# A change to a kernel

A Trainium2 kernel in Tile. Each change is traced through the code before it is run; then its result is given, and at the end why.

## The inputs

From the reference program:

~~~python
kernel_name = 'mk_sandwich_d1_jaxref_r4_856e08'
~~~

The reference program's inputs, by name, type and shape:

~~~text
L0_attn_hidden_states: float32 [4, 1024, 512]
L0_attn_W_in: float32 [512, 2048]
L0_attn_b_in: float32 [2048]
L0_attn_conv_w: float32 [4, 1024]
L0_attn_conv_b: float32 [1024]
L0_attn_W_x: float32 [1024, 160]
L0_attn_W_dt: float32 [128, 1024]
L0_attn_b_dt: float32 [1024]
L0_attn_W_out: float32 [1024, 512]
L0_attn_b_out: float32 [512]
L0_attn_a_log: float32 [1024, 16]
L0_attn_d_param: float32 [1024]
L0_ffn_SU_ug: float32 [512]
L0_ffn_SU_dp: float32 [2048]
L0_ffn_Wscale_ug: float32 [4096]
L0_ffn_Wscale_dp: float32 [512]
L0_ffn_W_up: float32 [2048, 512]
L0_ffn_W_gate: float32 [2048, 512]
L0_ffn_W_down: float32 [512, 2048]
~~~

## The kernel

This version passes the check below.

~~~python
from contextlib import ExitStack
import concourse.bass as bass
import concourse.tile as tile
from concourse import mybir
from concourse.masks import make_identity
from concourse._compat import with_exitstack
F32 = mybir.dt.float32
BF16 = mybir.dt.bfloat16
F16 = mybir.dt.float16
I32 = mybir.dt.int32
AF = mybir.ActivationFunctionType
ALU = mybir.AluOpType
AX = mybir.AxisListType
ACT = mybir.EngineType.Activation
DVE, POOL, PE = mybir.EngineType.DVE, mybir.EngineType.Pool, mybir.EngineType.PE
PSUM = bass.MemoryType.PSUM
DRAM = bass.MemoryType.DRAM
P = 128
NB, L, D = 4, 1024, 512
T = NB * L
DI, NS, DTR, KC = 1024, 16, 128, 4
FF = 2048
EPS = 1e-5
KD = D // P
ND = DI // P
NM = ND // 2
NF = FF // P
TC = 256
NTC = L // TC
NCH = T // TC
NJ = TC // P
DB = 64
GN = 4
NG = NS // GN
SLOTS = ND * NG
POOL_BLOCKS = (0, 2, 4, 6)
PARTS = ((0, 0), (0, 1), (1, 0))
XS = 2.0 ** 11
TOP = 2.0 ** 14
C_BIN = 0
C_CW = C_BIN + 2 * ND
C_CB = C_CW + KC * ND
C_BDT = C_CB + ND
C_DP = C_BDT + ND
C_SUU = C_DP + ND
C_SUD = C_SUU + KD
C_WS = C_SUD + NF
C_WSD = C_WS + 2 * NF
C_END = C_WSD + KD
def flat(ap):
    return ap.rearrange("p a b -> p (a b)")
@with_exitstack
def block_kernel(
    ctx: ExitStack,
    tc: tile.TileContext,
    x, w_in, w_x, w_dt, w_out, a_log, b_out, cols_in,
    w_down, w_up_t, w_gate_t, w_down_t, ws_dp, h128, out,
):
    nc = tc.nc
    cp = ctx.enter_context(tc.tile_pool(name="consts", bufs=1))
    sb = ctx.enter_context(tc.tile_pool(name="work", bufs=2))
    ps = ctx.enter_context(tc.tile_pool(name="mm", bufs=4, space=PSUM))
    ps_da = ctx.enter_context(tc.tile_pool(name="da", bufs=1, space=PSUM))
    ps_du = ctx.enter_context(tc.tile_pool(name="du", bufs=1, space=PSUM))
    ps_y = ctx.enter_context(tc.tile_pool(name="yt", bufs=1, space=PSUM))
    bcp = ctx.enter_context(tc.tile_pool(name="bc", bufs=1))
    fp = ctx.enter_context(tc.tile_pool(name="ffn", bufs=2))
    pr = ctx.enter_context(tc.tile_pool(name="prep", bufs=3))
    dr = ctx.enter_context(tc.tile_pool(name="scratch", bufs=1, space=DRAM))
    ident = cp.tile([P, P], F32, name="ident")
    make_identity(nc, ident)
    ones = cp.tile([P, P], F32, name="ones")
    nc.gpsimd.memset(ones, 1.0)
    mhalf = cp.tile([P, 2], F32, name="mhalf")
    nc.gpsimd.memset(mhalf, -0.5)
    cols = cp.tile([P, C_END], F32, name="cols")
    w_x_sb = cp.tile([P, ND, DTR + 2 * NS], F32, name="w_x_sb")
    w_dt_sb = cp.tile([P, DI], F32, name="w_dt_sb")
    a_sb = cp.tile([P, ND, NS], F32, name="a_sb")
    state = cp.tile([P, ND, NS], F32, name="state")
    halo = cp.tile([P, ND, KC - 1], F32, name="halo")
    b_out_sb = cp.tile([P, D], F32, name="b_out_sb")
    half = cp.tile([P, (KC + 1) * ND], F32, name="half")
    bgh = cp.tile([P, ND], F32, name="bgh")
    das = [ps_da.tile([P, 2, TC], F32, name=f"da_{q}") for q in range(2)]
    for t in das:
        nc.vector.memset(t[:, :, 0:1], 0.0)
    sc = cp.tile([P, 8], F32, name="sc")
    tf = cp.tile([P, NF], F32, name="tf")
    cf = cp.tile([P, NF], F32, name="cf")
    INV_H, INV_G, INV_G2, INV_D, INV_D2 = range(5)
    win_d = [dr.tile([P, 2, KD, 2 * P], F16, name=f"win_{m}", tag=f"win_{m}") for m in range(2 * NM)]
    ug_d = [dr.tile([P, 2, 2, 2, 2, P], F16, name=f"ug_{f}", tag=f"ug_{f}") for f in range(NF)]
    dn_d = [dr.tile([P, D // DB, 2, 2, DB], F16, name=f"dn_{q}", tag=f"dn_{q}") for q in range(NF // 2)]
    def col(at, i):
        return cols[:, at + i : at + i + 1]
    def mm(name):
        return ps.tile([P, 2, TC], F32, tag="mm", name=name)
    live = {}
    def across(src, n, name, before=False):
        pt = ps_y.tile([P, P], F32, tag="yt", name=f"{name}_t") if before else flat(mm(f"{name}_t"))[:, 0:P]
        nc.tensor.transpose(pt, src, ident)
        top = sb.tile([P, 1], F32, tag="top", name=f"{name}_top")
        nc.vector.tensor_reduce(top, pt, AX.X, ALU.max)
        dg = sb.tile([P, P], F32, tag="dg", name=f"{name}_dg", bufs=1)
        nc.vector.tensor_scalar(dg, ident, top, None, ALU.mult)
        pb = ps_du.tile([P, P], F32, tag="du", name=f"{name}_b") if before else flat(mm(f"{name}_b"))[:, 0:P]
        nc.tensor.matmul(pb, lhsT=ones, rhs=dg, start=True, stop=True)
        got = cp.tile([P, n], F32, name=f"{name}_got")
        nc.vector.tensor_copy(got, pb[:, 0:n])
        return got
    def power(dst, src):
        nc.vector.tensor_scalar(dst, src, 2.0 ** -60, None, ALU.max)
        nc.vector.tensor_scalar(dst.bitcast(I32), dst.bitcast(I32), 0x7F800000, None, ALU.bitwise_and)
    def ln_stats(src, name, scale):
        mv = sb.tile([P, NJ, 2], F32, tag="mv", name=f"mv_{name}", bufs=4)
        for j in range(NJ):
            st = sb.tile([P, 6], F32, tag="st", name=f"st_{name}_{j}", bufs=4)
            nc.vector.bn_stats(st, src[j])
            nc.vector.bn_aggr(mv[:, j, :], st)
        rs = sb.tile([P, NJ], F32, tag="rs", name=f"rs_{name}", bufs=4)
        nc.vector.tensor_scalar(rs, mv[:, :, 1], EPS, scale ** -2, ALU.add, ALU.mult)
        nc.gpsimd.tensor_tensor(rs, rs, mhalf, ALU.pow)
        return mv, rs
    def normalised(dst, src, mv, rs, j):
        nc.vector.tensor_scalar(dst, src, mv[:, j, 0:1], rs[:, j : j + 1], ALU.subtract, ALU.mult)
    def to_parts(dst, xn, j, name, whole=None):
        pt = ps.tile([P, KD, P], F32, tag="mm", name=f"pt_{name}_{j}")
        for k in range(KD):
            nc.tensor.transpose(pt[:, k, :], xn[:, k * P : (k + 1) * P], ident)
        at = slice(j * P, (j + 1) * P)
        if whole is not None:
            nc.scalar.copy(whole[:, :, at], pt)
        nc.scalar.copy(dst[:, 0, :, at], pt)
        nc.vector.tensor_tensor(dst[:, 1, :, at], pt, dst[:, 0, :, at], ALU.subtract)
    def load_x(c):
        for j in range(NJ):
            t = sb.tile([P, D], F32, tag="x", name=f"x_{c}_{j}")
            o = c * TC + j * P
            nc.sync.dma_start(t, x[o : o + P, :])
            live["x", c, j] = t
    def ln1(c):
        xs = [live.pop(("x", c, j)) for j in range(NJ)]
        mv, rs = ln_stats(xs, f"a{c}", XS)
        for j in range(NJ):
            xn = sb.tile([P, D], F32, tag="xn", name=f"xn_{c}_{j}")
            normalised(xn, xs[j], mv, rs, j)
            live["xn", c, j] = xn
    def ln1_parts(c, j):
        if c == 0 and j == 0:
            live["whole"] = sb.tile([P, KD, TC], F32, tag="sp_e", name="whole", bufs=1)
        if j == 0:
            live["xT", c] = sb.tile([P, 2, KD, TC], F16, tag="xT", name=f"xT_{c}")
        to_parts(live["xT", c], live.pop(("xn", c, j)), j, f"a{c}", live["whole"] if c == 0 else None)
    def stream(src, name):
        t = sb.tile(list(src.shape), src.dtype, tag="ring", name=name, bufs=5)
        nc.sync.dma_start(t, src)
        return t
    def in_proj(c, m, wt):
        pp = mm(f"pp_{c}_{m}")
        xT = live["xT", c]
        for i in range(2):
            n = 0
            for k in range(KD):
                for a, b in PARTS:
                    nc.tensor.matmul(
                        pp[:, i, :],
                        lhsT=wt[:, a, k, i * P : (i + 1) * P],
                        rhs=xT[:, b, k, :],
                        start=(n == 0),
                        stop=(n == KD * len(PARTS) - 1),
                    )
                    n += 1
        return pp
    def hidden(c, m):
        live["pp", c, m] = in_proj(c, m, stream(win_d[m], f"wh_{c}_{m}"))
    def hidden_whole(m):
        pp = live["pp", 0, m] = mm(f"pp_0_{m}")
        for i in range(2):
            for k in range(KD):
                nc.tensor.matmul(
                    pp[:, i, :], lhsT=wf[m][:, k, i * P : (i + 1) * P], rhs=live["whole"][:, k, :],
                    start=(k == 0), stop=(k == KD - 1),
                )
    def conv(c, m):
        pp = live["pp", c, m]
        pre = sb.tile([P, 2, TC + KC - 1], F32, tag="pre", name=f"pre_{c}_{m}")
        ds = slice(2 * m, 2 * m + 2)
        if c % NTC == 0:
            nc.gpsimd.memset(pre[:, :, 0 : KC - 1], 0.0)
        else:
            nc.gpsimd.tensor_copy(pre[:, :, 0 : KC - 1], halo[:, ds, :])
        for i in range(2):
            d = 2 * m + i
            nc.scalar.activation(
                pre[:, i, KC - 1 :], pp[:, i, :], AF.Identity, bias=col(C_BIN, d),
                scale=sc[:, INV_H : INV_H + 1] if c else 1.0 / XS,
            )
        for i in range(2):
            d = 2 * m + i
            nc.scalar.activation(
                pp[:, i, :], pre[:, i, 0:TC], AF.Identity,
                bias=half[:, KC * ND + d : KC * ND + d + 1], scale=half[:, d : d + 1],
            )
        for i in range(2):
            d = 2 * m + i
            for k in range(1, KC):
                nc.vector.scalar_tensor_tensor(
                    pp[:, i, :], pre[:, i, k : k + TC], half[:, k * ND + d : k * ND + d + 1], pp[:, i, :],
                    ALU.mult, ALU.add,
                )
        if c % NTC != NTC - 1:
            nc.gpsimd.tensor_copy(halo[:, ds, :], pre[:, :, TC:])
    def conv_silu(c, m):
        pp = live.pop(("pp", c, m))
        th = sb.tile([P, 2, TC], F32, tag="th", name=f"th_{c}_{m}")
        nc.scalar.activation(th, pp, AF.Tanh)
        u = sb.tile([P, 2, TC], F32, tag="u", name=f"u_{c}_{m}", bufs=6)
        nc.vector.scalar_tensor_tensor(u, th, 1.0, pp, ALU.add, ALU.mult)
        live["u", c, m] = u
    def gate(c, m):
        live["pg", c, m] = in_proj(c, NM + m, stream(win_d[NM + m], f"wg_{c}_{m}"))
    def gate_silu(c, m):
        pp = live.pop(("pg", c, m))
        g = sb.tile([P, 2, TC], F32, tag="g", name=f"g_{c}_{m}")
        for i in range(2):
            d = 2 * m + i
            by = dict(bias=bgh[:, d : d + 1], scale=sc[:, INV_G : INV_G + 1])
            nc.scalar.activation(g[:, i, :], pp[:, i, :], AF.Tanh, **by)
            nc.scalar.activation(pp[:, i, :], pp[:, i, :], AF.Identity, **by)
        nc.vector.scalar_tensor_tensor(g, g, 1.0, pp, ALU.add, ALU.mult)
        live["g", c, m] = g
    def x_proj(c):
        pp = mm(f"px_{c}")
        pb = mm(f"pxb_{c}") if c == 0 else pp
        def product(dst, cs, d):
            nc.tensor.matmul(
                dst, lhsT=w_x_sb[:, d, cs], rhs=live["u", c, d // 2][:, d % 2, :], start=(d == 0), stop=(d == ND - 1)
            )
        for d in range(ND):
            product(pb[0 : 2 * NS, 1, :], slice(DTR, DTR + 2 * NS), d)
            if c == 0:
                product(pp[:, 0, :], slice(0, DTR), d)
        if c:
            for d in range(ND):
                product(pp[:, 0, :], slice(0, DTR), d)
        live["px", c] = pp, pb
    def x_split(c):
        pp, pb = live.pop(("px", c))
        dt_in = sb.tile([P, TC], F32, tag="dtin", name=f"dtin_{c}")
        bc = sb.tile([2 * NS, TC], F32, tag="bc", name=f"bc_{c}")
        nc.scalar.copy(bc, pb[0 : 2 * NS, 1, :])
        nc.scalar.copy(dt_in, pp[:, 0, :])
        bcd = dr.tile([2 * NS, TC], F32, tag="bcd", name=f"bcd_{c}", bufs=2)
        nc.sync.dma_start(bcd, bc)
        live["dtin", c], live["bcd", c] = dt_in, bcd
    def spread(c, g):
        for i, what in enumerate("bc"):
            t = bcp.tile([P, GN, TC], F32, tag=f"{what}{g}", name=f"{what}{g}_{c}", bufs=1)
            n = i * NS + g * GN
            nc.sync.dma_start(
                flat(t),
                live["bcd", c][n : n + GN, :].rearrange("(o n) t -> o (n t)", o=1).to_broadcast([P, GN * TC]),
            )
            live[what, c, g] = t
    def delta_mm(c, m):
        pp = mm(f"pd_{c}_{m}")
        for i in range(2):
            d = 2 * m + i
            nc.tensor.matmul(
                pp[:, i, :], lhsT=w_dt_sb[:, d * P : (d + 1) * P], rhs=live["dtin", c], start=True, stop=True
            )
        live["pd", c, m] = pp
    def delta_in(c, m):
        if m % 2 == 0:
            live["dl", c, m // 2] = sb.tile([P, 4, TC], F32, tag="dl", name=f"dl_{c}_{m // 2}", bufs=3)
        dl, pp = live["dl", c, m // 2], live.pop(("pd", c, m))
        for i in range(2):
            nc.scalar.activation(dl[:, 2 * (m % 2) + i, :], pp[:, i, :], AF.Identity, bias=col(C_BDT, 2 * m + i))
    def softplus(c, m, n):
        dl = live["dl", c, m // 2][:, 2 * (m % 2) : 2 * (m % 2) + 2 * n, :]
        e = sb.tile([P, 2 * n, TC], F32, tag="sp_e", name=f"sp_e_{c}_{m}", bufs=1)
        w = sb.tile([P, 2 * n, TC], F32, tag="sp_w", name=f"sp_w_{c}_{m}", bufs=1)
        nc.scalar.activation(e, dl, AF.Abs)
        nc.scalar.activation(e, e, AF.Exp, scale=-1.0)
        nc.scalar.activation(w, e, AF.Ln, bias=1.0)
        nc.vector.scalar_tensor_tensor(dl, dl, 0.0, w, ALU.max, ALU.add)
        nc.vector.tensor_scalar(w, e, 1.0, 1.0, ALU.add, ALU.subtract)
        nc.gpsimd.tensor_tensor(e, e, w, ALU.subtract)
        nc.gpsimd.tensor_tensor(dl, dl, e, ALU.add)
    def delta(c, q):
        softplus(c, 2 * q, 2)
        if c % NTC:
            first_step(c, q)
    def first_step(c, q):
        if q == 0:
            live["a0", c] = sb.tile([P, ND, NS], F32, tag="a0", name=f"a0_{c}")
        dl, ds = live["dl", c, q], slice(4 * q, 4 * q + 4)
        a0 = live["a0", c][:, ds, :]
        nc.vector.tensor_tensor(a0, dl[:, :, 0:1].to_broadcast([P, 4, NS]), a_sb[:, ds, :], ALU.mult)
        nc.scalar.activation(a0, a0, AF.Exp)
    def scan(c, d, g):
        first, last = c % NTC == 0, c % NTC == NTC - 1
        m, i = d // 2, d % 2
        dl = live["dl", c, d // 4][:, d % 4, :]
        if g == 0 and i == 0:
            du = ps_du.tile([P, 2, TC], F32, tag="du", name=f"du_{c}_{m}")
            nc.vector.tensor_tensor(
                du, live["dl", c, d // 4][:, d % 4 : d % 4 + 2, :], live["u", c, m], ALU.mult
            )
            live["du", c, m] = du
        du = live["du", c, m][:, i, :]
        h = sb.tile([P, GN, TC], F32, tag="h", name=f"h_{c}_{d}_{g}", bufs=4)
        nc.vector.tensor_tensor(h, du.unsqueeze(1).to_broadcast([P, GN, TC]), live["b", c, g], ALU.mult)
        if not first:
            a0 = live["a0", c]
            if g == 0:
                nc.vector.tensor_tensor(a0[:, d, :], a0[:, d, :], state[:, d, :], ALU.mult)
            nc.vector.tensor_tensor(h[:, :, 0], h[:, :, 0], a0[:, d, g * GN : (g + 1) * GN], ALU.add)
        for q in range(GN // 2):
            da = das[q]
            for r in range(2):
                n = g * GN + 2 * q + r
                nc.scalar.activation(da[:, r, 1:], dl[:, 1:], AF.Exp, scale=a_sb[:, d, n : n + 1])
            hq = flat(h[:, 2 * q : 2 * q + 2, :])
            nc.vector.tensor_tensor_scan(hq, flat(da), hq, 0.0, ALU.mult, ALU.add)
        if not last:
            nc.gpsimd.tensor_copy(state[:, d, g * GN : (g + 1) * GN], h[:, :, TC - 1])
        nc.gpsimd.tensor_tensor(h, h, live["c", c, g], ALU.mult)
        if g == 0:
            live["yt", c, d] = ps_y.tile([P, NJ, P], F32, tag="yt", name=f"yt_{c}_{d}")
        yt = live["yt", c, d]
        for n in range(GN):
            for j in range(NJ):
                nc.tensor.matmul(
                    yt[:, j, :],
                    lhsT=h[:, n, j * P : (j + 1) * P],
                    rhs=ident,
                    is_transpose=True,
                    start=(g == 0 and n == 0 and j == 0),
                    stop=(g == NG - 1 and n == GN - 1 and j == NJ - 1),
                )
    def y_take(c, d):
        m, i = d // 2, d % 2
        if i == 0:
            live["ys", c, m] = sb.tile([P, 2, NJ, P], F32, tag="ys", name=f"ys_{c}_{m}", bufs=1)
        nc.scalar.copy(live["ys", c, m][:, i], live.pop(("yt", c, d)))
    def y_back(c, m):
        ys = live.pop(("ys", c, m))
        pb = mm(f"pb_{c}_{m}")
        for i in range(2):
            for j in range(NJ):
                nc.tensor.transpose(pb[:, i, j * P : (j + 1) * P], ys[:, i, j, :], ident)
        live["pb", c, m] = pb
    def y_end(c, m):
        pb, u, g = live.pop(("pb", c, m)), live["u", c, m], live.pop(("g", c, m))
        y = sb.tile([P, 2, TC], F32, tag="y", name=f"y_{c}_{m}", bufs=4)
        for i in range(2):
            nc.vector.scalar_tensor_tensor(
                y[:, i, :], u[:, i, :], col(C_DP, 2 * m + i), pb[:, i, :], ALU.mult, ALU.add
            )
        nc.gpsimd.tensor_tensor(y, y, g, ALU.mult)
        live["y", c, m] = y
    def out_proj(c, m):
        if m == 0:
            live["po", c] = [ps.tile([P, D], F32, tag="mm", name=f"po_{c}_{j}") for j in range(NJ)]
        wt = stream(w_out[2 * m * P : (2 * m + 2) * P, :].rearrange("(i p) o -> p i o", p=P), f"wo_{c}_{m}")
        for j in range(NJ):
            for i in range(2):
                nc.tensor.matmul(
                    live["po", c][j],
                    lhsT=live["y", c, m][:, i, j * P : (j + 1) * P],
                    rhs=wt[:, i, :],
                    start=(m == 0 and i == 0),
                    stop=(m == NM - 1 and i == 1),
                )
    def out_norm(c):
        po = live.pop(("po", c))
        for j in range(NJ):
            xr = sb.tile([P, D], F32, tag="xr", name=f"xr_{c}_{j}")
            o = c * TC + j * P
            nc.sync.dma_start(xr, x[o : o + P, :])
            live["xr", c, j] = xr
        os = []
        for j in range(NJ):
            o = sb.tile([P, D], F32, tag="o", name=f"o_{c}_{j}")
            nc.vector.tensor_tensor(o, po[j], b_out_sb, ALU.add)
            os.append(o)
        mv, rs = ln_stats(os, f"b{c}", 1.0)
        for j in range(NJ):
            normalised(os[j], os[j], mv, rs, j)
            x1 = sb.tile([P, D], F32, tag="x1", name=f"x1_{c}_{j}", bufs=4)
            nc.gpsimd.tensor_tensor(x1, os[j], live.pop(("xr", c, j)), ALU.add)
            live["x1", c, j] = x1
    def ln2(c):
        xs = [live["x1", c, j] for j in range(NJ)]
        mv, rs = ln_stats(xs, f"c{c}", XS)
        for j in range(NJ):
            xn = sb.tile([P, D], F32, tag="xn", name=f"xm_{c}_{j}")
            normalised(xn, xs[j], mv, rs, j)
            live["xm", c, j] = xn
    def ln2_parts(c, j):
        if j == 0:
            live["zT", c] = fp.tile([P, 2, KD, TC], F16, tag="zT", name=f"zT_{c}", bufs=1)
        to_parts(live["zT", c], live.pop(("xm", c, j)), j, f"c{c}")
    def inner(c, f):
        wt = stream(ug_d[f].rearrange("p g k a l o -> p g (k a l o)"), f"wu_{c}_{f}")
        wt = wt.rearrange("p g (k a l o) -> p g k a l o", k=2, a=2, l=2)
        pp = mm(f"pf_{c}_{f}")
        zT = live["zT", c]
        for w in range(2):
            n = 0
            for k in range(KD):
                for a, b in PARTS:
                    nc.tensor.matmul(
                        pp[:, w, :], lhsT=wt[:, w, k // 2, a, k % 2, :], rhs=zT[:, b, k, :],
                        start=(n == 0), stop=(n == KD * len(PARTS) - 1),
                    )
                    n += 1
        live["pf", c, f] = pp
    def inner_act(c, f):
        if f == 0:
            live["hp", c] = fp.tile([P, NF, 2, TC], F16, tag="hp", name=f"hp_{c}", bufs=1)
        if f % 2 == 0:
            live["hf", c] = fp.tile([P, 2, TC], F32, tag="hf", name=f"hf_{c}_{f}", bufs=2)
        pp, hf = live.pop(("pf", c, f)), live["hf", c]
        th = fp.tile([P, TC], F32, tag="ft", name=f"ft_{c}_{f}", bufs=3)
        nc.scalar.activation(th, pp[:, 0, :], AF.Tanh, scale=tf[:, f : f + 1])
        nc.vector.scalar_tensor_tensor(th, th, 1.0, pp[:, 0, :], ALU.add, ALU.mult)
        nc.vector.scalar_tensor_tensor(hf[:, f % 2, :], pp[:, 1, :], cf[:, f : f + 1], th, ALU.mult, ALU.mult)
    def inner_parts(c, f):
        hp, hf = live["hp", c], live.pop(("hf", c))
        at = slice(f - 1, f + 1)
        nc.scalar.copy(hp[:, at, 0, :], hf)
        nc.gpsimd.tensor_tensor(hp[:, at, 1, :], hf, hp[:, at, 0, :], ALU.subtract)
    def down(c, q):
        if q == 0:
            live["pq", c] = [ps.tile([P, D], F32, tag="mm", name=f"pq_{c}_{j}") for j in range(NJ)]
        wt = stream(dn_d[q].rearrange("p b f a o -> p b (f a o)"), f"wd_{c}_{q}")
        wt = wt.rearrange("p b (f a o) -> p b f a o", f=2, a=2)
        hp = live["hp", c]
        for j in range(NJ):
            for i in range(2):
                for a, b in PARTS:
                    nc.tensor.matmul(
                        live["pq", c][j],
                        lhsT=hp[:, 2 * q + i, b, j * P : (j + 1) * P],
                        rhs=wt[:, :, i, a, :],
                        start=(q == 0 and i == 0 and (a, b) == PARTS[0]),
                        stop=(q == NF // 2 - 1 and i == 1 and (a, b) == PARTS[-1]),
                    )
    def down_end(c):
        pq = live.pop(("pq", c))
        mv = sb.tile([P, NJ, 2], F32, tag="mv", name=f"mv_d{c}", bufs=4)
        for j in range(NJ):
            st = sb.tile([P, 6], F32, tag="st", name=f"st_d{c}_{j}", bufs=4)
            nc.vector.bn_stats(st, pq[j])
            nc.vector.bn_aggr(mv[:, j, :], st)
        rs = sb.tile([P, NJ], F32, tag="rs", name=f"rs_d{c}", bufs=4)
        nc.vector.tensor_scalar(rs, mv[:, :, 1], sc[:, INV_D2 : INV_D2 + 1], EPS, ALU.mult, ALU.add)
        nc.gpsimd.tensor_tensor(rs, rs, mhalf, ALU.pow)
        nc.vector.tensor_scalar(rs, rs, sc[:, INV_D : INV_D + 1], None, ALU.mult)
        for j in range(NJ):
            o = sb.tile([P, D], F32, tag="o", name=f"e_{c}_{j}")
            normalised(o, pq[j], mv, rs, j)
            nc.gpsimd.tensor_tensor(o, o, live.pop(("x1", c, j)), ALU.add)
            at = c * TC + j * P
            nc.sync.dma_start(out[at : at + P, :], o)
    load_x(0)
    nc.scalar.dma_start(cols, cols_in)
    wh = fp.tile([P, NM, KD, 2 * P], F32, tag="hp", name="wh", bufs=1)
    wf = [wh[:, m] for m in range(NM)]
    wf += [bcp.tile([P, KD, 2 * P], F32, tag=t, name=f"wf_{t}") for t in ("b2", "c2", "b3", "c3")]
    for m in range(NM):
        nc.sync.dma_start(wf[m], w_in[m])
    nc.sync.dma_start(w_x_sb, w_x)
    nc.sync.dma_start(w_dt_sb, w_dt)
    nc.sync.dma_start(a_sb, a_log)
    for m in range(NM, 2 * NM):
        nc.sync.dma_start(wf[m], w_in[m])
    with tc.manual_schedule(engines={ACT, DVE, POOL, PE}):
        nc.vector.tensor_scalar(half, cols[:, C_CW : C_CW + (KC + 1) * ND], 0.5, None, ALU.mult)
        ln1(0)
        for j in range(NJ):
            ln1_parts(0, j)
        for m in range(NM):
            hidden_whole(m)
            conv(0, m)
            if m > 0:
                conv_silu(0, m - 1)
        conv_silu(0, NM - 1)
        nc.scalar.activation(a_sb, a_sb, AF.Exp)
        x_proj(0)
        x_split(0)
        for g in range(2):
            spread(0, g)
        delta_mm(0, 0)
        delta_in(0, 0)
        softplus(0, 0, 1)
        nc.vector.tensor_scalar(a_sb, a_sb, -1.0, None, ALU.mult)
    for m in range(1, NM):
        delta_mm(0, m)
        delta_in(0, m)
    softplus(0, 1, 1)
    softplus(0, 2, 2)
    src = pr.tile([P, P], F32, tag="mx", name="wm", bufs=1)
    nc.gpsimd.memset(src, 0.0)
    for m in range(2 * NM):
        nc.vector.tensor_reduce(src[:, m : m + 1], flat(wf[m]), AX.X, ALU.max, apply_absolute_value=True)
    nc.vector.tensor_reduce(src[:, 8:9], cols[:, C_SUU : C_SUU + KD], AX.X, ALU.max, apply_absolute_value=True)
    got = across(src, 9, "wi", True)
    top = pr.tile([P, 2], F32, name="wtop", bufs=1)
    nc.vector.tensor_reduce(top, got[:, 0:8].rearrange("p (a b) -> p a b", a=2), AX.X, ALU.max)
    power(top, top)
    nc.vector.tensor_scalar(sc[:, INV_H : INV_H + 1], top[:, 0:1], 1.0 / (TOP * XS), None, ALU.mult)
    nc.vector.tensor_scalar(sc[:, INV_G : INV_G + 1], top[:, 1:2], 0.5 / (TOP * XS), None, ALU.mult)
    nc.vector.tensor_scalar(top, top, 1.0 / TOP, None, ALU.mult)
    nc.vector.reciprocal(top, top)
    su2 = pr.tile([P, 1], F32, name="su2", bufs=1)
    nc.vector.tensor_tensor(su2, got[:, 8:9], got[:, 8:9], ALU.mult)
    nc.vector.tensor_scalar(bgh, cols[:, C_BIN + ND : C_BIN + 2 * ND], 0.5, None, ALU.mult)
    for m in (4, 6, 5, 7, 0, 1, 2, 3):
        t = sb.tile([P, 2, KD, 2 * P], F16, tag="ring", name=f"wi_{m}", bufs=5)
        s = top[:, m // NM : m // NM + 1]
        nc.scalar.activation(t[:, 0], wf[m], AF.Copy, scale=s)
        nc.vector.scalar_tensor_tensor(t[:, 1], wf[m], s, t[:, 0], ALU.mult, ALU.subtract)
        nc.sync.dma_start(win_d[m], t)
    for g in range(2, NG):
        spread(0, g)
    nc.sync.dma_start(b_out_sb, b_out.to_broadcast([P, D]))
    load_x(1)
    dsq = pr.tile([P, KD, 4], F32, name="dsq", bufs=1)
    h_sb = pr.tile([P, P], F32, name="h_sb", bufs=1)
    nh_sb = pr.tile([P, P], F32, name="nh_sb", bufs=1)
    ones16 = pr.tile([P, P], BF16, name="ones16", bufs=1)
    pws = pr.tile([P, 2, NF // 2], F32, name="pws", bufs=1)
    rf = pr.tile([P, NF], F32, name="rf", bufs=1)
    pf = pr.tile([P, NF], F32, name="pf", bufs=1)
    ph = pr.tile([P, KD], F32, name="ph", bufs=1)
    nc.gpsimd.memset(ph, 0.5)
    nc.gpsimd.memset(ones16, 1.0)
    nc.sync.dma_start(h_sb, h128)
    nc.vector.tensor_scalar(nh_sb, h_sb, -1.0, None, ALU.mult)
    def norms_down(m, q):
        t = pr.tile([P, 2, D], F32, tag="pa", name=f"ntd_{m}_{q}")
        nc.sync.dma_start(
            t, w_down[m * P : (m + 1) * P, 2 * q * D : (2 * q + 2) * D].rearrange("p (i h) -> p i h", i=2)
        )
        for i in range(2):
            nc.scalar.activation(t[:, i, :], t[:, i, :], AF.Square, accum_out=dsq[:, m, 2 * q + i : 2 * q + i + 1])
    def scales_inner():
        t = pr.tile([P, P], F32, tag="mx", name="stop", bufs=1)
        nc.gpsimd.memset(t, 0.0)
        def pairs(ap):
            return ap.rearrange("p (b i) -> p b i", i=2)
        def spread2(w):
            return pws[:, w, :].unsqueeze(2).to_broadcast([P, NF // 2, 2])
        ws_u, ws_g = cols[:, C_WS : C_WS + NF], cols[:, C_WS + NF : C_WS + 2 * NF]
        nc.vector.tensor_tensor(pairs(tf), pairs(ws_g), spread2(1), ALU.mult)
        nc.vector.tensor_tensor(pairs(cf), pairs(ws_u), spread2(0), ALU.mult)
        nc.vector.tensor_tensor(cf, cf, tf, ALU.mult)
        nc.vector.scalar_tensor_tensor(pf, cf, -1.0, cf, ALU.mult, ALU.max)
        power(pf, pf)
        nc.vector.tensor_tensor(rf, pf, cols[:, C_SUD : C_SUD + NF], ALU.mult)
        nc.vector.tensor_reduce(t[:, 0:1], rf, AX.X, ALU.max, apply_absolute_value=True)
        got = across(t, 1, "ffn")
        nc.vector.tensor_scalar(tf, tf, 0.5 / (TOP * XS), None, ALU.mult)
        nc.vector.tensor_scalar(pf, pf, 4.0 * D / TOP, None, ALU.mult)
        inv = pr.tile([P, NF], F32, name="inv", bufs=1)
        nc.vector.reciprocal(inv, pf)
        nc.vector.scalar_tensor_tensor(cf, cf, 0.5 / (TOP * XS) ** 2, inv, ALU.mult, ALU.mult)
        return got
    def scales_down(top_rf):
        t = pr.tile([P, P], F32, tag="mx", name="dtop", bufs=1)
        nc.gpsimd.memset(t, 0.0)
        nd = pr.tile([P, KD], F32, name="nd", bufs=1)
        nc.vector.tensor_reduce(nd, dsq, AX.X, ALU.add)
        nc.gpsimd.tensor_tensor(nd, nd, ph[:, 0:KD], ALU.pow)
        nc.vector.tensor_tensor(nd, nd, cols[:, C_WSD : C_WSD + KD], ALU.mult)
        nc.vector.tensor_reduce(t[:, 0:1], nd, AX.X, ALU.max, apply_absolute_value=True)
        got = across(t, 1, "dn")
        pd = pr.tile([P, 1], F32, name="pdn", bufs=1)
        nc.vector.tensor_tensor(pd, got, top_rf, ALU.mult)
        nc.vector.tensor_scalar(pd, pd, 4.0 * D / TOP, None, ALU.mult)
        power(pd, pd)
        nc.vector.tensor_scalar(sc[:, INV_D : INV_D + 1], pd, 1.0 / TOP, None, ALU.mult)
        nc.vector.tensor_tensor(
            sc[:, INV_D2 : INV_D2 + 1], sc[:, INV_D : INV_D + 1], sc[:, INV_D : INV_D + 1], ALU.mult
        )
        sd = pr.tile([P, 1], F32, name="sd", bufs=1)
        nc.vector.reciprocal(sd, sc[:, INV_D : INV_D + 1])
        nc.vector.tensor_tensor(rf, pf, cols[:, C_SUD : C_SUD + NF], ALU.mult)
        nc.vector.tensor_scalar(rf, rf, sd, float(FF) ** -0.5, ALU.mult, ALU.mult)
    def butterfly(eng, dst, src, s):
        a = src.rearrange("p (a b s) t -> p a b (s t)", b=2, s=s)
        o = dst.rearrange("p (a b s) t -> p a b (s t)", b=2, s=s)
        eng.tensor_tensor(o[:, :, 0, :], a[:, :, 0, :], a[:, :, 1, :], ALU.add)
        eng.tensor_tensor(o[:, :, 1, :], a[:, :, 0, :], a[:, :, 1, :], ALU.subtract)
    def ug_load(w, b):
        t = pr.tile([P, KD, 2 * P], F32, tag="pa", name=f"ta_{w}_{b}")
        nc.sync.dma_start(t, (w_up_t, w_gate_t)[w][b])
        sq = pr.tile([P, KD, 2 * P], BF16, tag="sq", name=f"sq_{w}_{b}", bufs=1)
        nc.scalar.activation(sq, t, AF.Square)
        pt = mm(f"pl_{w}_{b}")
        for k in range(KD):
            nc.tensor.matmul(pt[:, 0, :], lhsT=ones16, rhs=sq[:, k, :], start=(k == 0), stop=(k == KD - 1))
        if w == 0:
            live["len"] = pr.tile([P, 2], F32, tag="len", name=f"len_{b}", bufs=2)
        nc.vector.tensor_reduce(live["len"][:, w : w + 1], pt[:, 0, :], AX.X, ALU.max)
        if b in POOL_BLOCKS:
            t1 = pr.tile([P, KD, 2 * P], F32, tag="pa", name=f"tb_{w}_{b}")
            butterfly(nc.gpsimd, t1, t, 1)
            t = t1
        live["ug", w, b] = t
    def ug_scale(b):
        v = live["len"]
        nc.vector.tensor_scalar(v, v, su2, None, ALU.mult)
        nc.gpsimd.tensor_tensor(v, v, ph[:, 0:2], ALU.pow)
        power(v, v)
        nc.vector.tensor_copy(pws[:, :, b], v)
        nc.vector.tensor_scalar(v, v, 1.0 / TOP, None, ALU.mult)
        nc.vector.reciprocal(v, v)
        sg = live["sg"] = pr.tile([P, 2, KD], F32, tag="sg", name=f"sg_{b}", bufs=2)
        for w in range(2):
            nc.vector.tensor_scalar(
                sg[:, w, :], cols[:, C_SUU : C_SUU + KD], v[:, w : w + 1], float(D) ** -0.5, ALU.mult, ALU.mult
            )
    def ug_parts(w, b):
        t, sg = live.pop(("ug", w, b)), live["sg"]
        for a1 in range(2):
            st = pr.tile([P, 2, 2, 2, P], F16, tag="st", name=f"st_{w}_{b}_{a1}", bufs=2)
            pt = mm(f"pu_{w}_{b}_{a1}")
            for a0 in range(2):
                a = 2 * a1 + a0
                if b in POOL_BLOCKS:
                    terms = [(a0, 0), (2 + a0, a1)]
                else:
                    terms = [(q, bin(a & q).count("1") % 2) for q in range(KD)]
                for q, neg in terms:
                    nc.tensor.matmul(
                        pt[:, a0, :], lhsT=nh_sb if neg else h_sb, rhs=t[:, q, :],
                        start=(q == terms[0][0]), stop=(q == terms[-1][0]),
                    )
            for a0 in range(2):
                src = pt[:, a0, :].rearrange("p (i o) -> p i o", i=2)
                s1 = sg[:, w, 2 * a1 + a0 : 2 * a1 + a0 + 1]
                nc.scalar.activation(st[:, :, 0, a0], src, AF.Copy, scale=s1)
                nc.vector.scalar_tensor_tensor(st[:, :, 1, a0], src, s1, st[:, :, 0, a0], ALU.mult, ALU.subtract)
            for i in range(2):
                nc.sync.dma_start(ug_d[2 * b + i][:, 1 - w, a1], st[:, i])
    def dn_load(b):
        t = pr.tile([P, NF, DB], F32, tag="pa", name=f"da_{b}")
        nc.sync.dma_start(t, w_down_t[b])
        wsb = pr.tile([P, DB], F32, tag="wsb", name=f"wsb_{b}")
        nc.sync.dma_start(wsb, ws_dp[:, b * DB : (b + 1) * DB].to_broadcast([P, DB]))
        t1 = pr.tile([P, NF, DB], F32, tag="pa", name=f"db_{b}")
        butterfly(nc.gpsimd, t1, t, 1)
        butterfly(nc.gpsimd, t, t1, 2)
        butterfly(nc.vector, t1, t, 4)
        butterfly(nc.vector, t, t1, 8)
        nc.gpsimd.tensor_tensor(t, t, wsb.unsqueeze(1).to_broadcast([P, NF, DB]), ALU.mult)
        live["dn", b] = t
    def dn_parts(b, h):
        t = live["dn", b]
        pt = ps.tile([P, 8, DB], F32, tag="mm", name=f"pn_{b}_{h}")
        nc.tensor.matmul(flat(pt), lhsT=h_sb, rhs=flat(t[:, 8 * h : 8 * h + 8, :]), start=True, stop=True)
        v = pr.tile([P, 8, DB], F32, tag="sq", name=f"dv_{b}_{h}", bufs=1)
        nc.vector.tensor_tensor(v, pt, rf[:, 8 * h : 8 * h + 8].unsqueeze(2).to_broadcast([P, 8, DB]), ALU.mult)
        st = pr.tile([P, 8, 2, DB], F16, tag="st", name=f"dst_{b}_{h}", bufs=2)
        nc.scalar.copy(st[:, :, 0], v)
        nc.vector.tensor_tensor(st[:, :, 1], v, st[:, :, 0], ALU.subtract)
        for q in range(4):
            nc.sync.dma_start(dn_d[4 * h + q][:, b], st[:, 2 * q : 2 * q + 2])
    ln1(1)
    for j in range(NJ):
        ln1_parts(1, j)
    def window(c):
        todo = {}
        def at(slot, fn):
            todo.setdefault(slot, []).append(fn)
        more = c + 1 < NCH
        for d in range(ND - 1):
            at(4 * d + 5, lambda d=d: y_take(c, d))
        for m in range(NM - 1):
            at(8 * m + 9, lambda m=m: y_back(c, m))
            at(8 * m + 10, lambda m=m: y_end(c, m))
        if c > 0:
            at(1, lambda: (y_take(c - 1, ND - 1), y_back(c - 1, NM - 1)))
            at(2, lambda: y_end(c - 1, NM - 1))
        if c > 1:
            for q in range(NF // 2):
                at(q // 2, lambda q=q: down(c - 2, q))
            at(5, lambda: down_end(c - 2))
        if c > 0:
            for m in range(NM):
                at(4 + m, lambda m=m: out_proj(c - 1, m))
            at(9, lambda: out_norm(c - 1))
            at(10, lambda: ln2(c - 1))
            at(11, lambda: [ln2_parts(c - 1, j) for j in range(NJ)])
        gates = [8, 10, 20, 26]
        for m in range(NM):
            at(gates[m], lambda m=m: gate(c, m))
            at(gates[m] + 1, lambda m=m: gate_silu(c, m))
        if more:
            hs_ = [7, 9, 13, 17]
            for m in range(NM):
                at(hs_[m], lambda m=m: hidden(c + 1, m))
                at(hs_[m] + 1, lambda m=m: conv(c + 1, m))
                at(hs_[m] + 2, lambda m=m: conv_silu(c + 1, m))
            at(21, lambda: x_proj(c + 1))
            at(23, lambda: x_split(c + 1))
            for m in range(NM):
                at(24 + m // 2, lambda m=m: delta_mm(c + 1, m))
                at(25 + m // 2, lambda m=m: delta_in(c + 1, m))
            for q in range(2):
                at(27, lambda q=q: delta(c + 1, q))
            for g in range(NG):
                at(28 + g, lambda g=g: spread(c + 1, g))
        if c + 2 < NCH:
            at(20, lambda: load_x(c + 2))
            at(26, lambda: ln1(c + 2))
            at(28, lambda: [ln1_parts(c + 2, j) for j in range(NJ)])
        if c > 0:
            for f in range(NF):
                s = 12 + f * (SLOTS - 13) // NF
                at(s, lambda f=f: inner(c - 1, f))
                at(s + 1, lambda f=f: inner_act(c - 1, f))
                if f % 2 == 1:
                    at(s + 1, lambda f=f: inner_parts(c - 1, f))
        if c == 0:
            for b in range(NF // 2):
                at(4 * b, lambda b=b: (ug_load(0, b), ug_load(1, b)))
                at(4 * b + 1, lambda b=b: ug_scale(b))
                at(4 * b + 2, lambda b=b: (ug_parts(0, b), ug_parts(1, b)))
            for n in range(8):
                at(10 + 2 * n, lambda n=n: norms_down(n // 2, n % 2))
            at(31, lambda: scales_down(scales_inner()))
        if c == 1:
            for b in range(D // DB):
                at(3 * b, lambda b=b: dn_load(b))
                for h in range(2):
                    at(3 * b + h, lambda b=b, h=h: dn_parts(b, h))
        last = max(todo) if todo else 0
        assert last <= SLOTS, last
        for d in range(ND):
            for g in range(NG):
                scan(c, d, g)
                for fn in todo.get(d * NG + g, ()):
                    fn()
        for fn in todo.get(SLOTS, ()):
            fn()
    for c in range(NCH):
        window(c)
    c = NCH - 1
    y_take(c, ND - 1)
    y_back(c, NM - 1)
    y_end(c, NM - 1)
    for q in range(NF // 2):
        down(c - 1, q)
    for m in range(NM):
        out_proj(c, m)
    down_end(c - 1)
    out_norm(c)
    ln2(c)
    for j in range(NJ):
        ln2_parts(c, j)
    for f in range(NF):
        inner(c, f)
        if f > 0:
            inner_act(c, f - 1)
            if f % 2 == 0:
                inner_parts(c, f - 1)
    inner_act(c, NF - 1)
    inner_parts(c, NF - 1)
    for q in range(NF // 2):
        down(c, q)
    down_end(c)
def kernel(**inputs):
    import numpy as _np
    import concourse.bacc as _bacc
    import concourse.tile as _tile
    from concourse.bass_utils import run_bass_kernel_spmd as _run
    g = {k: _np.asarray(v) for k, v in inputs.items()}
    def columns(name):
        a = g[name].reshape(-1, P)
        return a.T
    h = _np.ones((1, 1), _np.float32)
    while h.shape[0] < P:
        h = _np.block([[h, h], [h, -h]])
    def blocks(a, n):
        return a.reshape(-1, P, a.shape[1] // n, n).transpose(2, 1, 0, 3)
    arrays = {
        "x": g["L0_attn_hidden_states"].reshape(T, D),
        "w_in": blocks(g["L0_attn_W_in"], 2 * P),
        "w_x": blocks(g["L0_attn_W_x"], DTR + 2 * NS)[0],
        "w_dt": g["L0_attn_W_dt"],
        "w_out": g["L0_attn_W_out"],
        "a_log": g["L0_attn_a_log"].reshape(ND, P, NS).transpose(1, 0, 2),
        "b_out": g["L0_attn_b_out"].reshape(1, D),
        "cols": _np.concatenate(
            [
                columns("L0_attn_b_in"),
                columns("L0_attn_conv_w"),
                columns("L0_attn_conv_b"),
                columns("L0_attn_b_dt"),
                columns("L0_attn_d_param"),
                columns("L0_ffn_SU_ug"),
                columns("L0_ffn_SU_dp"),
                columns("L0_ffn_Wscale_ug"),
                columns("L0_ffn_Wscale_dp"),
            ],
            axis=1,
        ),
        "w_down": g["L0_ffn_W_down"],
        "w_up_t": blocks(g["L0_ffn_W_up"].T, 2 * P),
        "w_gate_t": blocks(g["L0_ffn_W_gate"].T, 2 * P),
        "w_down_t": blocks(g["L0_ffn_W_down"].T, DB),
        "ws_dp": g["L0_ffn_Wscale_dp"].reshape(1, D),
        "h128": h,
    }
    arrays = {f"in_{k}_dram": _np.ascontiguousarray(v) for k, v in arrays.items()}
    nc = _bacc.Bacc("TRN2", target_bir_lowering=False, num_devices=1, dynamic_dma_scratch_size=1024)
    args = [
        nc.dram_tensor(k, a.shape, mybir.dt.from_np(a.dtype), kind="ExternalInput").ap()
        for k, a in arrays.items()
    ]
    args.append(nc.dram_tensor("out_0_dram", (T, D), F32, kind="ExternalOutput").ap())
    with _tile.TileContext(nc, schedule_with_timeline_sim=True) as tc:
        if True:
            block_kernel(tc, *args)
    r = _run(nc, [arrays], core_ids=[0])
    return r.results[0]["out_0_dram"].reshape(NB, L, D)
~~~

## The check

Each version is built for the chip and then run in the instruction-level simulator with its race detector on. The run must end, and the outputs must be finite and agree with the reference within bounds. A version can fail by a data race, a semaphore race, a deadlock, NaN or inf, wrong values, a read of memory that it has not written, or a refusal by the build. The simulator fills memory that was never written with NaN and refuses most reads of bytes that still belong to an earlier tile. Tile gives a tile its slot at its first write; tiles of one tag take their slots in the order in which the code first writes them, while other ready work may be reordered; a deadlock over slots is found when the kernel is built.

## Change 1, to the kernel above

~~~diff
--- before.py
+++ after.py
@@ -34,6 +34,7 @@
 NG = NS // GN
 SLOTS = ND * NG
 POOL_BLOCKS = (0, 2, 4, 6)
+DOWN_BLOCKS = ((0, 1, 2, 3), (4, 5, 6, 7))
 PARTS = ((0, 0), (0, 1), (1, 0))
 XS = 2.0 ** 11
 TOP = 2.0 ** 14
@@ -535,7 +536,7 @@
     ones16 = pr.tile([P, P], BF16, name="ones16", bufs=1)
     pws = pr.tile([P, 2, NF // 2], F32, name="pws", bufs=1)
     rf = pr.tile([P, NF], F32, name="rf", bufs=1)
-    pf = pr.tile([P, NF], F32, name="pf", bufs=1)
+    pd = pr.tile([P, 1], F32, name="pd", bufs=1)
     ph = pr.tile([P, KD], F32, name="ph", bufs=1)
     nc.gpsimd.memset(ph, 0.5)
     nc.gpsimd.memset(ones16, 1.0)
@@ -548,6 +549,22 @@
         )
         for i in range(2):
             nc.scalar.activation(t[:, i, :], t[:, i, :], AF.Square, accum_out=dsq[:, m, 2 * q + i : 2 * q + i + 1])
+    def scales_down():
+        t = pr.tile([P, P], F32, tag="mx", name="dtop", bufs=1)
+        nc.gpsimd.memset(t, 0.0)
+        nd = pr.tile([P, KD], F32, name="nd", bufs=1)
+        nc.vector.tensor_reduce(nd, dsq, AX.X, ALU.add)
+        nc.gpsimd.tensor_tensor(nd, nd, ph, ALU.pow)
+        nc.vector.tensor_tensor(nd, nd, cols[:, C_WSD : C_WSD + KD], ALU.mult)
+        nc.vector.tensor_reduce(t[:, 0:1], nd, AX.X, ALU.max, apply_absolute_value=True)
+        nc.vector.tensor_reduce(t[:, 1:2], cols[:, C_SUD : C_SUD + NF], AX.X, ALU.max, apply_absolute_value=True)
+        got = across(t, 2, "dn")
+        nc.vector.tensor_tensor(pd, got[:, 0:1], got[:, 1:2], ALU.mult)
+        power(pd, pd)
+        nc.vector.tensor_scalar(pd, pd, 1.0 / TOP, None, ALU.mult)
+        sd = pr.tile([P, 1], F32, name="sd", bufs=1)
+        nc.vector.reciprocal(sd, pd)
+        nc.vector.tensor_scalar(rf, cols[:, C_SUD : C_SUD + NF], sd, float(FF) ** -0.5, ALU.mult, ALU.mult)
     def scales_inner():
         t = pr.tile([P, P], F32, tag="mx", name="stop", bufs=1)
         nc.gpsimd.memset(t, 0.0)
@@ -559,38 +576,17 @@
         nc.vector.tensor_tensor(pairs(tf), pairs(ws_g), spread2(1), ALU.mult)
         nc.vector.tensor_tensor(pairs(cf), pairs(ws_u), spread2(0), ALU.mult)
         nc.vector.tensor_tensor(cf, cf, tf, ALU.mult)
-        nc.vector.scalar_tensor_tensor(pf, cf, -1.0, cf, ALU.mult, ALU.max)
-        power(pf, pf)
-        nc.vector.tensor_tensor(rf, pf, cols[:, C_SUD : C_SUD + NF], ALU.mult)
-        nc.vector.tensor_reduce(t[:, 0:1], rf, AX.X, ALU.max, apply_absolute_value=True)
+        nc.vector.tensor_reduce(t[:, 0:1], cf, AX.X, ALU.max, apply_absolute_value=True)
         got = across(t, 1, "ffn")
         nc.vector.tensor_scalar(tf, tf, 0.5 / (TOP * XS), None, ALU.mult)
-        nc.vector.tensor_scalar(pf, pf, 4.0 * D / TOP, None, ALU.mult)
-        inv = pr.tile([P, NF], F32, name="inv", bufs=1)
-        nc.vector.reciprocal(inv, pf)
-        nc.vector.scalar_tensor_tensor(cf, cf, 0.5 / (TOP * XS) ** 2, inv, ALU.mult, ALU.mult)
-        return got
-    def scales_down(top_rf):
-        t = pr.tile([P, P], F32, tag="mx", name="dtop", bufs=1)
-        nc.gpsimd.memset(t, 0.0)
-        nd = pr.tile([P, KD], F32, name="nd", bufs=1)
-        nc.vector.tensor_reduce(nd, dsq, AX.X, ALU.add)
-        nc.gpsimd.tensor_tensor(nd, nd, ph[:, 0:KD], ALU.pow)
-        nc.vector.tensor_tensor(nd, nd, cols[:, C_WSD : C_WSD + KD], ALU.mult)
-        nc.vector.tensor_reduce(t[:, 0:1], nd, AX.X, ALU.max, apply_absolute_value=True)
-        got = across(t, 1, "dn")
-        pd = pr.tile([P, 1], F32, name="pdn", bufs=1)
-        nc.vector.tensor_tensor(pd, got, top_rf, ALU.mult)
-        nc.vector.tensor_scalar(pd, pd, 4.0 * D / TOP, None, ALU.mult)
-        power(pd, pd)
-        nc.vector.tensor_scalar(sc[:, INV_D : INV_D + 1], pd, 1.0 / TOP, None, ALU.mult)
+        power(got, got)
+        nc.vector.tensor_scalar(got, got, 4.0 * D / TOP, None, ALU.mult)
+        nc.vector.tensor_tensor(sc[:, INV_D : INV_D + 1], got, pd, ALU.mult)
         nc.vector.tensor_tensor(
             sc[:, INV_D2 : INV_D2 + 1], sc[:, INV_D : INV_D + 1], sc[:, INV_D : INV_D + 1], ALU.mult
         )
-        sd = pr.tile([P, 1], F32, name="sd", bufs=1)
-        nc.vector.reciprocal(sd, sc[:, INV_D : INV_D + 1])
-        nc.vector.tensor_tensor(rf, pf, cols[:, C_SUD : C_SUD + NF], ALU.mult)
-        nc.vector.tensor_scalar(rf, rf, sd, float(FF) ** -0.5, ALU.mult, ALU.mult)
+        nc.vector.reciprocal(got, got)
+        nc.vector.tensor_scalar(cf, cf, got, 0.5 / (TOP * XS) ** 2, ALU.mult, ALU.mult)
     def butterfly(eng, dst, src, s):
         a = src.rearrange("p (a b s) t -> p a b (s t)", b=2, s=s)
         o = dst.rearrange("p (a b s) t -> p a b (s t)", b=2, s=s)
@@ -674,6 +670,10 @@
     ln1(1)
     for j in range(NJ):
         ln1_parts(1, j)
+    for m in range(KD):
+        for q in range(2):
+            norms_down(m, q)
+    scales_down()
     def window(c):
         todo = {}
         def at(slot, fn):
@@ -732,14 +732,12 @@
                 at(4 * b, lambda b=b: (ug_load(0, b), ug_load(1, b)))
                 at(4 * b + 1, lambda b=b: ug_scale(b))
                 at(4 * b + 2, lambda b=b: (ug_parts(0, b), ug_parts(1, b)))
-            for n in range(8):
-                at(10 + 2 * n, lambda n=n: norms_down(n // 2, n % 2))
-            at(31, lambda: scales_down(scales_inner()))
-        if c == 1:
-            for b in range(D // DB):
-                at(3 * b, lambda b=b: dn_load(b))
-                for h in range(2):
-                    at(3 * b + h, lambda b=b, h=h: dn_parts(b, h))
+            at(31, scales_inner)
+        for i, b in enumerate(DOWN_BLOCKS[c] if c < 2 else ()):
+            n = (4 + 7 * i, 4 * i)[c]
+            at(n, lambda b=b: dn_load(b))
+            for h in range(2):
+                at(n + 1 + h, lambda b=b, h=h: dn_parts(b, h))
         last = max(todo) if todo else 0
         assert last <= SLOTS, last
         for d in range(ND):
~~~

### Trace

1. The hunks, in order.
- `DOWN_BLOCKS`: blocks 0-3 for window 0, blocks 4-7 for window 1.
- `pf` [P,16] is replaced by a persistent `pd` [P,1] in `pr`.
- New `scales_down()`: tag "mx", `across(t, 2, "dn")` (two "mm" PSUM tiles, "top", "dg"); writes `pd`, `sd`, `rf`.
- `scales_inner` uses one global scale `got`; writes `sc[INV_D]`, `sc[INV_D2]`, `tf`, `cf`.
- The eight `norms_down` calls (tag "pa") and `scales_down` move ahead of `window(0)`.
- `dn_load` (two "pa", one "wsb") and `dn_parts` ("mm", "sq", "st") move: half into window 0, half into window 1.

2. Algebra. Let C be the raw `cf`, G = power(max|C|)·4D/TOP and pd = power(nd·su)/TOP. Then `cf` = C·k/G, `rf` = SUD·FF^-0.5/pd and `INV_D` = G·pd. The down product carries 1/(G·pd), and `INV_D` cancels it. In the old code `cf` = C·k/pf and `rf` = pf·SUD·FF^-0.5/INV_D, so the same true value results. `across` leaves in `pb[:, n]` the maximum of column n on every partition, so `got[:,0:1]` and `got[:,1:2]` are the two maxima. Columns 2 onward of `t` are zero from the memset.

3. fp16 range. A weight element after the normalised Hadamard is at most nd·su, and power(x) > x/2, so it stays below 2·TOP = 32768 < 65504. For `hf`: th ≤ 2|pp0|, and each |pp| ≤ 2·TOP·XS·√D. With |C|/power < 2, hf ≤ [0.5/(TOP·XS)²]·2·TOP/(4D)·2·4·(TOP·XS)²·D = 2·TOP. This is finite. Features with small |C| lose low bits under the global scale, but they also contribute proportionally less to the sum. The input distribution is not printed.

4. Writers before readers. `dsq[:, m, 2q+i]` for m 0-3, q 0-1, i 0-1 covers all 16 columns before the reduce. `ph` is [P,4] and matches `nd`. `rf` is written before window 0, and its first read is `dn_parts(0,0)` at slot 5. `pd` is read at slot 31. `tf` and `cf` are written at slot 31 of window 0 and first read outside `scales_inner` at slot 13 of window 1. `sc[INV_D]` is first read in window 2. `down(0, q)` at slots 0-3 of window 2 needs all eight blocks of `dn_d`. Window 0 has n = 4, 11, 18, 25 with parts up to slot 27. Window 1 has n = 0, 4, 8, 12 with parts up to slot 14. Every block is covered. The new instructions include VectorE work with fp32 pointer scalars and the GpSimd pow on SBUF tiles.

5. "pa" (3 slots) in window 0. `ug_load` runs at 4b. For an even b it makes four tiles (ta0, tb0, ta1, tb1), where each ta is freed once its Square and butterfly finish and each tb is held until `ug_parts` at 4b+2. For an odd b it makes ta0 and ta1, both held until 4b+2. Within a slot the ug entry is appended first, so `dn_load` follows it.

6. Trip i=0, slot 4 (b=1, odd). The write order is `ta_0_1`, `ta_1_1`, `da_0`, `db_0`. The first three fill the three slots. `db_0` is first written by `butterfly(nc.gpsimd, t1, t, 1)`, which reads `da_0`, and `da_0` lives until `dn_parts(0,1)`. So `db_0` needs `ta_0_1` or `ta_1_1` freed. Their last readers are the matmuls of `ug_parts(w,1)`, which the code places at slot 6. Can these run ahead of the stalled butterfly?

7. Tags needed by `ug_parts(0,1)`. Its "mm" tiles are `pu_0_1_0` and `pu_0_1_1`. Slot 5 runs `ug_scale(1)` and then `dn_parts(0,0)`, which creates `pn_0_0` with tag "mm". Slot 6 then creates `pu_0_1_0`. Tiles of one tag are first written in code order, so `pu_0_1_0` is written after `pn_0_0`. The first write of `pn_0_0` is `nc.tensor.matmul(flat(pt), lhsT=h_sb, rhs=flat(t[:, 8*h:8*h+8, :]))`, which reads the finished `da_0`. That needs all four butterflies, and so needs `db_0`.

8. The cycle is therefore:
- `db_0` needs a free "pa" slot.
- A slot frees only when `ta_0_1` or `ta_1_1` is released.
- That needs the `pu_*_1_*` matmuls.
- Those come after `pn_0_0` in tag order.
- `pn_0_0` needs `da_0` finished.
- `da_0` needs `db_0`.

The "st" tag in `pr` closes the same loop. `dst_0_0` precedes `st_0_1_0`, although the ta tiles are released by the matmuls alone. Spare "mm" banks do not help, because the block is one of order and not of space.

9. Is there an escape through slot timing? `ta_0_1`, `ta_1_1` and `da_0` precede `db_0` in tag order, so all three hold slots when `db_0` asks for one. `bufs=3` comes from the pool and `dn_load` does not override it. For odd b `ug_load` makes no copy, so `live["ug", w, b]` is the ta tile itself. No line frees a slot early.

10. Slots 0-3 for comparison (b=0). ta0, tb0 and ta1 fill the slots, ta0 is freed after its butterfly, and tb1 takes that slot. The norms tiles ahead of the window are released after their in-place Squares and wait on nothing later. No stall arises before slot 4.

11. Remaining trips.
- i=1: `dn_load(1)` is at slot 11, after `ug_parts(.,2)` at slot 10, so both tiles fit. At slot 12 `ta_0_3` and `ta_1_3` join `da_1` once `db_1` is freed, and the parts run at 12 and 13. This trip closes.
- i=2: at slot 18 `dn_load(2)` follows `ug_parts(.,4)` in code, so the tb tiles free first. Slot 20 adds two ta tiles beside `da_2`, which makes three.
- i=3: at slot 25 `tb_0_6` and `tb_1_6` are held until slot 26. `da_3` takes the third slot and `db_3` waits. At slot 26 `ug_parts` precedes `dn_parts(3,0)` in the list, so the `pu` tiles come before `pn_3_0` and the wait resolves. This is exactly the ordering that trip 0 lacks.
- Window 1 has no ug work, so two "pa" tiles per block fit.

12. Space. `pf` and `inv` (64 bytes each) go away, and `dn_got` gains one column. Tag sizes are unchanged.

13. Weighing. The arithmetic is consistent and stays in fp16 range, and every moved read has its writer. The cycle at slots 4-6 of window 0 follows from three "pa" slots and the first-write order of "mm", so it holds on every schedule. It should be found when the kernel is built, before any value is computed. The forecast is a deadlock over slots.

Verdict before the run: it deadlocks (chance of passing: 6 in 100).

### Result

The version deadlocked.

~~~text
DeadlockException: Deadlock detected!
Tile wsb_3_2081 (needed by I-2082, InstDMACopy from kernel.py::651) is waiting for a slot of tag 'wsb' of pool 'prep' (bufs=3); all of that tag's slots are held by wsb_0_762, wsb_1_1252, wsb_2_1694.
Tile xr_1_0_4795 (needed by I-4796, InstDMACopy from kernel.py::383) is waiting for a slot of tag 'xr' of pool 'work' (bufs=2); all of that tag's slots are held by xr_0_0_2900, xr_0_1_2902.
Tile pre_1_2_1401 (needed by I-1402, InstTensorCopy from kernel.py::193) is waiting for a slot of tag 'pre' of pool 'work' (bufs=2); all of that tag's slots are held by pre_1_0_1001, pre_1_1_1161.
Tile x_4_0_5503 (needed by I-5504, InstDMACopy from kernel.py::141) is waiting for a slot of tag 'x' of pool 'work' (bufs=2); all of that tag's slots are held by x_3_0_3669, x_3_1_3671.
Tile wh_1_3_1572 (needed by I-1573, InstDMACopy from kernel.py::158) is waiting for a slot of tag 'ring' of pool 'work' (bufs=5); all of that tag's slots are held by wg_0_0_974, wg_0_1_1134, wh_1_0_926, wh_1_1_1075, wh_1_2_1335.
Tile db_0_764 (needed by I-765, InstTensorTensor from kernel.py::593) is waiting for a slot of tag 'pa' of pool 'prep' (bufs=3); all of that tag's slots are held by da_0_760, ta_0_1_739, ta_1_1_750.
Tile ys_0_1_1333 (needed by I-1334, InstTensorCopy from kernel.py::348) is waiting for a slot of tag 'ys' of pool 'work' (bufs=1); all of that tag's slots are held by ys_0_0_792.
Tile yt_0_3_1274 (needed by I-1275, InstMatmult from kernel.py::336) is waiting for a slot of tag 'yt' of pool 'yt' (bufs=1); all of that tag's slots are held by yt_0_2_965.
Tile h_0_4_0_1502 (needed by I-1503, InstTensorTensor from kernel.py::315) is waiting for a slot of tag 'h' of pool 'work' (bufs=4); all of that tag's slots are held by h_0_3_0_1264, h_0_3_1_1315, h_0_3_2_1383, h_0_3_3_1478.
Tile du_0_3_1980 (needed by I-1981, InstTensorTensor from kernel.py::309) is waiting for a slot of tag 'du' of pool 'du' (bufs=1); all of that tag's slots are held by du_0_2_1500.
[cut]
~~~

## Trying a fix

Steps 6 to 8 already found this fault. The message's `db_0_764` waits for tag `pa` (bufs=3), held by `da_0_760`, `ta_0_1_739` and `ta_1_1_750`, exactly the three tiles named there. Block 0 must start where no `ug` block is open: after `ug_parts`, with `db` released before the next load.

~~~diff
--- before.py
+++ after.py
@@ -735,5 +735,5 @@
             at(31, scales_inner)
         for i, b in enumerate(DOWN_BLOCKS[c] if c < 2 else ()):
-            n = (4 + 7 * i, 4 * i)[c]
+            n = (2 + 8 * i, 4 * i)[c]
             at(n, lambda b=b: dn_load(b))
             for h in range(2):
~~~

Loads move to slots 2, 10, 18 and 26, each after `ug_parts` of an even block; parts end at slot 28. The next `ug_load` is odd and needs two `pa` tiles beside `da`, three in all, without waiting for later `pn` tiles. No tile grows. The remaining risks are a slot order in `mm` that the first deadlock hid, and the accuracy of the single global scale in `cf`; both look small. Chance of passing: 88 in 100.

The patched version passed the check.

The run confirms that `n = (2 + 8 * i, 4 * i)[c]` cures the deadlock, and that the `mm` order and the scales in `cf` pass this check's bounds; the patched version was not run on a chip. All eight down blocks keep their windows. Window 0's loads start two slots earlier to one slot later than in the change, and its last part moves from slot 27 to 28. The "must" in the forecast is too strong: a block may also load beside an open `ug` block if the `pu` tiles that free its slots come before its own first `pn` tile in the code, as step 11 argues for slot 25; that placing was not run.

## Why change 1 failed

The rule that decides the case is Tile's: tiles of one tag are first written in code order. A ready matmul cannot take an "mm" tile ahead of an earlier one whose inputs wait, even with banks free. Before the change `dn_load` ran only under `if c == 1`, where no `ug_load` competes for "pa".

On a chip. The build stops while the instructions are being ordered, so no program exists and nothing reaches a chip.

The trace in hindsight. The forecast was right, and steps 6 to 8 decided it; the printed part of the message, which is cut, leaves the "mm" order of steps 7 and 8 unnamed. One remark in step 8 goes too far: the "st" order does not close the loop by itself. As the same step says, the ta tiles are released by the `pu` matmuls alone, and `st_0_1_0` only empties a `pu` tile afterwards. Step 4 says that `sc[INV_D]` is first read in window 2; `scales_inner` already reads it at slot 31 of window 0, for `INV_D2`, but after writing it, so no harm follows. The range bounds of step 3 do not depend on the inputs; only the low bits lost under the global scale do. The patched version carries the same scales and passes, which settles that doubt for these inputs in the simulator. The trips of step 11 at slots 11, 18 and 25 were not run to their end in the failing version, and the patched version moves them to 10, 18 and 26, so its run tests only the load at slot 18 where the change put it. The run showed no second fault.

To carry over. When a step that takes tiles of a shared tag moves to another place in the code, count the tiles of that tag still held there. If it must wait, check that nothing the holders' releases wait for, whether through data, a full tag, the first-write order of any tag or an order fixed by the kernel such as `manual_schedule`, or in another way, needs the tile that is waiting.
